# A change to a kernel

A Trainium2 kernel in Tile. Each change is traced through the code before it is run; then its result is given, and at the end why.

## The inputs

From the reference program:

~~~python
kernel_name = 'mk_cond_resid_d2_seqx_1024_8a9c8b'
def setup_inputs(seed: int = 0):
    np.random.seed(seed)
    _w = jnp.asarray
    def _rec_inputs():
        import jax
        import jax.numpy as jnp
        _rk = jax.random.key(seed)
        x = -0.000125 + 0.9999 * jax.random.normal(jax.random.fold_in(_rk, 1), (64, 256, 1024), jnp.float32)
        _lenS = 256 - jax.random.randint(jax.random.fold_in(_rk, 7), (64,), 0, max(1, 256 // 4) + 1, jnp.int32)
        _lenS2 = 256 - jax.random.randint(jax.random.fold_in(_rk, 8), (64,), 0, max(1, 256 // 4) + 1, jnp.int32)
        cond_1024 = (-0.00493535 + 1.00056 * jax.random.normal(jax.random.fold_in(_rk, 11), (64, 1024), jnp.float32))
        return x, cond_1024
    x, cond_1024 = _rec_inputs()
    def _L0_cond_setup():
        import jax, jax.numpy as jnp
        import numpy as np
        N, T, D, H = (64, 512, 1024, 1024)
        key = jax.random.key(seed)
        k1, k2, k3, k4 = jax.random.split(key, 4)
        x = jax.random.normal(k1, (N, T, D), dtype=jnp.float32)
        h0 = jax.random.normal(k2, (N, H), dtype=jnp.float32)
        Wx = jax.random.normal(k3, (D, H), dtype=jnp.float32) / np.sqrt(D)
        Wh = jax.random.normal(k4, (H, H), dtype=jnp.float32) / np.sqrt(H)
        b = jnp.zeros((H,), dtype=jnp.float32)
        return {'x': x, 'h0': h0, 'Wx': Wx, 'Wh': Wh, 'b': b}
    _L0_cond_all = _L0_cond_setup()
    _L0_cond_in = {k: v for k, v in _L0_cond_all.items() if k in ('Wx', 'Wh', 'b', )}
    del _L0_cond_all
    def _L1_cond_setup():
        import jax, jax.numpy as jnp
        import numpy as np
        INV_SQRT2 = 0.7071067811865476
        key = jax.random.key(seed)
        k1, k2, k3, k4 = jax.random.split(key, 4)
        B, N, d = (8, 4096, 1024)
        scale = 1.0 / np.sqrt(d)
        return {'v': jax.random.normal(k1, (B, N, d), dtype=jnp.float32), 'q_pool': jax.random.normal(k2, (B, d), dtype=jnp.float32), 'W1': jax.random.normal(k3, (d, d), dtype=jnp.float32) * scale, 'b1': jnp.zeros((d,), dtype=jnp.float32), 'W2': jax.random.normal(k4, (d, d), dtype=jnp.float32) * scale, 'b2': jnp.zeros((d,), dtype=jnp.float32)}
    _L1_cond_all = _L1_cond_setup()
    _L1_cond_in = {k: v for k, v in _L1_cond_all.items() if k in ('W1', 'b1', 'W2', 'b2', )}
    del _L1_cond_all
    return {
        "x": x,
        "cond_1024": cond_1024,
        "L0_cond_Wx": _L0_cond_in["Wx"],
        "L0_cond_Wh": _L0_cond_in["Wh"],
        "L0_cond_b": _L0_cond_in["b"],
        "L1_cond_W1": _L1_cond_in["W1"],
        "L1_cond_b1": _L1_cond_in["b1"],
        "L1_cond_W2": _L1_cond_in["W2"],
        "L1_cond_b2": _L1_cond_in["b2"],
    }
~~~

## The kernel

This version passes the check below.

~~~python
from contextlib import ExitStack
import numpy as np
import concourse.bacc as bacc
import concourse.bass as bass
import concourse.tile as tile
from concourse import mybir
from concourse._compat import with_exitstack
from concourse.bass_utils import run_bass_kernel_spmd
F32 = mybir.dt.float32
F32R = mybir.dt.float32r
I32 = mybir.dt.int32
BF16 = mybir.dt.bfloat16
AF = mybir.ActivationFunctionType
ALU = mybir.AluOpType
N, T, D = 64, 256, 1024
P = 128
R = 32
Q = P // R
B = D // P
G = N // R
F = D // Q
W = G * F
E = F // 2
KB = B // 2
S = 2
M = 2
NP = T // S
HALF = 512
HIGH = -(1 << 12)
UP = float(1 << 12)
DOWN = 1.0 / UP
WARM = 6
LATE = 3
AHEAD = 2
ALONE = LATE + B + 1
RINGS = 1024
BLOCK = 256
PLACE = 60
@with_exitstack
def tile_cond_resid(
    ctx: ExitStack,
    tc: tile.TileContext,
    xT: bass.AP,
    xN: bass.AP,
    condT: bass.AP,
    wx: bass.AP,
    wh: bass.AP,
    w1T: bass.AP,
    w2T: bass.AP,
    b: bass.AP,
    b1: bass.AP,
    b2: bass.AP,
    yT: bass.AP,
):
    nc = tc.nc
    const = ctx.enter_context(tc.tile_pool(name="const", bufs=1))
    wpool = ctx.enter_context(tc.tile_pool(name="weights", bufs=B))
    slabs = ctx.enter_context(tc.tile_pool(name="slabs", bufs=AHEAD + 4))
    split = ctx.enter_context(tc.tile_pool(name="split", bufs=1))
    xwpool = ctx.enter_context(tc.tile_pool(name="xw", bufs=3))
    work = ctx.enter_context(tc.tile_pool(name="work", bufs=2))
    sums = ctx.enter_context(tc.tile_pool(name="sums", bufs=1))
    dram = ctx.enter_context(tc.tile_pool(name="dram", bufs=2, space=bass.MemoryType.DRAM))
    one_pool = ctx.enter_context(tc.tile_pool(name="acc1", bufs=1, space=bass.MemoryType.PSUM))
    pairs = {}
    def slab(name: str):
        return slabs.tile([P, D], F32, tag="slab", name=name)
    def load_x(i: int):
        pairs[i] = slab(f"x{i}")
        return nc.sync.dma_start(out=pairs[i], in_=xT[i])
    def high_bits(v, name: str):
        t = split.tile([P, D], I32, tag="high", name=name)
        nc.vector.tensor_scalar(out=t, in0=v.bitcast(I32), scalar1=HIGH, scalar2=None, op0=ALU.bitwise_and)
        return t[:].bitcast(F32)
    def sums_tile(name: str):
        return wpool.tile([P, D], F32, tag="t", bufs=3 * KB // 2, name=name)
    def load_weight(k: int):
        raw = sums_tile(f"wx{k}") if k < 3 * KB // 2 else slab(f"wx{k}")
        (nc.sync if k else nc.scalar).dma_start(out=raw, in_=wx[k])
        return raw
    def split_weight(raw, k: int) -> list:
        w0 = high_bits(raw[:], f"wx_high{k}")
        three = [wpool.tile([P, D], F32R, tag=f"wx{i}", name=f"wx{i}_{k}") for i in range(3)]
        nc.scalar.copy(three[0], w0)
        nc.vector.tensor_sub(three[1], raw, w0)
        w1 = three[1][:].bitcast(F32)
        nc.vector.scalar_tensor_tensor(out=three[2], in0=w1, scalar=-UP, in1=w0, op0=ALU.mult, op1=ALU.add)
        nc.scalar.activation(three[1], w1, AF.Copy, scale=UP)
        return three
    def load_bias(v: bass.AP, pool, tag: str, name: str):
        t = pool.tile([P, G, F], F32, tag=tag, name=name)
        for q in range(Q):
            for g in range(G):
                nc.sync.dma_start(out=t[q * R : (q + 1) * R, g, :], in_=v[q : q + 1, :].broadcast_to((R, F)))
        return t[:].rearrange("p g f -> p (g f)")
    def halves(w):
        v = w[:].rearrange("p (q c e) -> p c q e", q=Q, c=2)
        return v[:, 0], v[:, 1]
    class StrassenWeight:
        def __init__(self, raw: list):
            b11, b12, b21, b22 = ([halves(v)[c] for v in raw[r * KB : (r + 1) * KB]] for r in range(2) for c in range(2))
            self.b12 = b12
            self.sides = {1: b11, 2: b21, 3: b22, 7: b12}
        def new(self, i: int, a: list, b: list) -> None:
            out = self.sides[i] = []
            for k in range(KB):
                if k % 2 == 0:
                    two = sums_tile(f"t{i}_{k}")[:].rearrange("p (k q e) -> p k q e", k=2, q=Q)
                out.append(two[:, k % 2])
                nc.vector.tensor_sub(out[k], a[k], b[k])
        def first(self) -> None:
            self.new(5, self.b12, self.sides[1])
        def second(self) -> None:
            self.new(6, self.sides[3], self.sides[5])
        def third(self) -> None:
            b = self.sides
            for k in range(KB):
                nc.vector.tensor_sub(self.b12[k], b[3][k], self.b12[k])
        def fourth(self) -> None:
            self.new(4, self.sides[2], self.sides[6])
    def strassen_product(out, a, i: int, first: bool = False) -> None:
        for k in range(KB):
            for q in range(Q):
                nc.tensor.matmul(
                    out=out[q * R : (q + 1) * R],
                    lhsT=a[:, k * R : (k + 1) * R],
                    rhs=wh_s.sides[i][k][:, q],
                    start=first and k == 0,
                    stop=k == KB - 1,
                    skip_group_check=True,
                    tile_position=(0, q * R),
                )
    def plain_product(ps, vT, w, k: int, of=None, start: bool = True, stop: bool = True) -> None:
        for g in range(G):
            col = of(g) if of else (g * B + k) * R
            for q in range(Q):
                nc.tensor.matmul(
                    out=ps[q * R : (q + 1) * R, g * F : (g + 1) * F],
                    lhsT=vT[:, col : col + R],
                    rhs=w[:, q * F : (q + 1) * F],
                    start=start and k == 0 and g == 0,
                    stop=stop and k == B - 1,
                    skip_group_check=True,
                    tile_position=(0, q * R),
                )
    def strassen_sides(hT, t: int):
        a11, a12, a21, a22 = (hT[:, i * E : (i + 1) * E] for i in range(4))
        s = sums.tile([P, 4, E], F32, tag="s", name=f"s{t}")
        nc.vector.tensor_add(s[:, 0], a21, a22)
        nc.vector.tensor_sub(s[:, 2], a11, a21)
        nc.vector.tensor_sub(s[:, 1], s[:, 0], a11)
        nc.vector.tensor_sub(s[:, 3], a12, s[:, 1])
        return {1: a11, 2: a12, 3: s[:, 3], 4: a22, 5: s[:, 0], 6: s[:, 1], 7: s[:, 2]}
    def flat(v):
        return v[:].rearrange("p i e -> p (i e)")
    def put(xw, t: int):
        acc = bank("acc", f"acc{t}")
        nc.scalar.copy(acc, flat(xw))
        return acc
    def h_product(acc, a: dict, t: int):
        m16, m57 = (bank(f"m{i}", f"m{i}_{t}") for i in (16, 57))
        m16, m5, m7 = m16[:, :E], m57[:, :E], m57[:, E : 2 * E]
        part = [acc[:, i * E : (i + 1) * E] for i in range(3)]
        y = sums.tile([P, 4, E], F32, tag="y", name=f"y{t}")
        u = sums.tile([P, E], F32, tag="u", name=f"u{t}")
        strassen_product(m16, a[1], 1, True)
        nc.scalar.copy(y[:, 0], m16)
        strassen_product(part[0], a[2], 2) if t != S else None
        strassen_product(m5, a[5], 5, True)
        strassen_product(m16, a[6], 6)
        nc.scalar.copy(u, m16)
        strassen_product(m7, a[7], 7)
        strassen_product(part[0], a[2], 2) if t == S else None
        if t == 1:
            for k in range(B - 2, B):
                gate_block(k)
        nc.vector.tensor_add(
            y[:, 1:3], m57[:, : 2 * E].rearrange("p (i e) -> p i e", i=2), u[:].unsqueeze(1).broadcast_to((P, 2, E))
        )
        nc.vector.tensor_add(y[:, 3], m7, y[:, 1])
        strassen_product(part[2], a[4], 4)
        strassen_product(part[1], a[3], 3)
        h = work.tile([P, W], F32, tag="h", bufs=1, name=f"h{t}")
        nc.vector.tensor_add(h, acc, flat(y))
        return h
    def bank(tag: str, name: str):
        return one_pool.tile([P, HALF], F32, tag=tag, name=name)
    def x_matmul(acc, v, which: int, h: int, k: int, start=False, stop=False) -> None:
        nc.tensor.matmul(
            out=acc[h],
            lhsT=v[:, k * P : (k + 1) * P],
            rhs=wx_s[k][which][:, h * HALF : (h + 1) * HALF],
            start=start and k == 0,
            stop=stop and k == B - 1,
        )
    class XWork:
        def __init__(self, i: int):
            self.i, x = i, pairs[i]
            self.high = high_bits(x[:], f"x_high{i}")
        def split(self) -> None:
            self.low()
            self.difference()
        def low(self) -> None:
            i, x = self.i, pairs[self.i]
            self.x1 = split.tile([P, D], F32R, tag="x1", name=f"x1_{i}")
            nc.vector.tensor_sub(self.x1, x, self.high)
        def difference(self) -> None:
            i = self.i
            self.x2 = split.tile([P, D], F32R, tag="x2", name=f"x2_{i}")
            nc.vector.scalar_tensor_tensor(
                out=self.x2, in0=self.high, scalar=1.0 + DOWN, in1=pairs[i], op0=ALU.mult, op1=ALU.subtract
            )
        def cast(self) -> None:
            self.x0 = split.tile([P, D], F32R, tag="x0", name=f"x0_{self.i}")
            nc.scalar.copy(self.x0, self.high)
        def begin(self) -> None:
            self.mixed = [bank(f"mixed{h}", f"mixed{h}_{self.i}") for h in range(2)]
            self.main = [bank(f"main{h}", f"main{h}_{self.i}") for h in range(2)]
        def take_mixed(self) -> None:
            self.sum = split.tile([P, D], F32, tag="sum", name=f"sum_{self.i}")
            for h in range(2):
                s = self.sum[:, h * HALF : (h + 1) * HALF]
                nc.scalar.activation(s, self.mixed[h], AF.Copy, scale=-1.0)
                nc.gpsimd.tensor_add(s, s, b_row[:, h * HALF : (h + 1) * HALF])
        def block(self, k: int) -> None:
            for h in range(2):
                x_matmul(self.main, self.x0, 0, h, k, start=True)
            for h in range(2):
                x_matmul(self.mixed, self.x2, 2, h, k, True, True)
            for h in range(2):
                x_matmul(self.main, self.x1, 1, h, k, stop=True)
        def whole(self, aligned: bool = False) -> None:
            self.begin()
            for h in range(2):
                for k in range(B):
                    x_matmul(self.mixed, self.x2, 2, h, k, True, True)
            for h in range(2):
                for k in range(B):
                    x_matmul(self.main, self.x1, 1, h, k, start=True)
            for h in range(2):
                for k in range(B):
                    if aligned and h == 1 and k == B - 2:
                        nc.tensor.addr_align(BLOCK, PLACE)
                    x_matmul(self.main, self.x0, 0, h, k, stop=True)
        def first(self) -> None:
            self.cast()
            self.begin()
            def low() -> None:
                for k in range(B):
                    x_matmul(self.main, self.x1, 1, 0, k, start=True)
            low() if self.i == 2 else None
            for h in range(2):
                for k in range(B):
                    x_matmul(self.mixed, self.x2, 2, h, k, True, True)
            self.take_mixed()
            low() if self.i > 2 else None
        def second(self) -> None:
            for k in range(B):
                x_matmul(self.main, self.x1, 1, 1, k, start=True)
            for h in range(2):
                for k in range(B):
                    x_matmul(self.main, self.x0, 0, h, k, stop=True)
        def finish(self) -> list:
            for h in range(2):
                self.finish_half(h)
            return self.relay()
        def finish_half(self, h: int) -> None:
            v = self.sum[:, h * HALF : (h + 1) * HALF]
            nc.vector.scalar_tensor_tensor(
                out=v, in0=self.main[h], scalar=1.0 + DOWN, in1=v, op0=ALU.mult, op1=ALU.add
            )
        def relay(self) -> list:
            return self.reload(self.store()[0])
        def store(self):
            d = dram.tile([P, D], F32, tag="sum_d", name=f"sum_d{self.i}")
            return d, nc.sync.dma_start(out=d, in_=self.sum)
        def reload(self, d, late: bool = False) -> list:
            d = d[:].rearrange("(s g m) (q f) -> s q m g f", s=S, g=G, q=Q)
            xw = []
            for s in range(S):
                name = f"xw{self.i * S + s}"
                if late and (self.i * S + s) % 4 == 3:
                    t = const.tile([P, 4, E], F32, tag="h0T", name=name)
                else:
                    t = xwpool.tile([P, 4, E], F32, tag="xw", name=name)
                for q in range(Q):
                    nc.sync.dma_start(
                        out=t[q * R : (q + 1) * R].rearrange("m (g c) e -> m g (c e)", g=G), in_=d[s, q]
                    )
                xw.append(t)
            return xw
    h0T = const.tile([P, W], F32, tag="h0T", name="h0T")
    b_row = const.tile([P, D], F32, tag="b_row", name="b_row")
    wx_raw = [load_weight(0)]
    pairs[0] = slab("x0")
    for part in (slice(0, 2 * P), slice(2 * P, D)):
        nc.sync.dma_start(out=pairs[0][:, part], in_=xT[0][:, part])
        if part.start == 0:
            wx_raw.append(load_weight(1))
    load_x(1)
    wx_raw += [load_weight(k) for k in range(2, B)]
    nc.sync.dma_start(out=h0T, in_=condT)
    wx_s, wh_raw = [], []
    for k in range(B):
        wh_raw.append(wpool.tile([P, D], F32, tag="wh", name=f"wh_{k}"))
        nc.sync.dma_start(out=wh_raw[k], in_=wh[k])
    b_n = load_bias(b.rearrange("o (q f) -> (o q) f", q=Q), xwpool, "xw", "b_n")
    nc.sync.dma_start(out=b_row, in_=b.broadcast_to((P, D)))
    load_x(2)
    ctx.enter_context(tc.manual_schedule(engines={mybir.EngineType.PE}))
    in_order = ExitStack()
    in_order.enter_context(tc.manual_schedule(engines={mybir.EngineType.DVE, mybir.EngineType.Activation}))
    idle = const.tile([P, W], BF16, tag="spare", name="idle")
    nc.vector.memset(idle, 0.0)
    for _ in range(WARM):
        nc.tensor.matmul(out=bank("m16", "unused"), lhsT=idle[:, :P], rhs=idle, start=True, stop=True)
    acc, acc1, gate_ps = bank("acc", "acc0"), bank("m57", "acc1_raw"), bank("gate", "gate_ps1")
    def x_block(k: int) -> None:
        for s, ps in enumerate((acc, acc1)):
            plain_product(ps, pairs[0], wx_raw[k], k, lambda g: (k * S + s) * N + g * R, stop=s == 1)
    def h_block(k: int) -> None:
        plain_product(acc, h0T, wh_raw[k], k, start=False)
    w1 = []
    def load_w1(k: int) -> None:
        w1.append(sums_tile(f"w1_{k}") if k < 3 * KB // 2 else slab(f"w1_{k}"))
        nc.sync.dma_start(out=w1[k], in_=w1T[k])
    def split_block(k: int) -> None:
        wx_s.append(split_weight(wx_raw[k], k))
    def gate_block(k: int) -> None:
        plain_product(gate_ps, h0T, w1[k], k)
    for k in range(B):
        x_block(k)
        split_block(k)
        if k == 0:
            now = XWork(1)
            now.split()
            now.cast()
            now.begin()
        if k in (3, 5):
            now.block(k // 4)
    for k in range(B):
        load_w1(k)
    for k in range(B):
        h_block(k)
    b1_n = load_bias(b1, const, "spare", "b1_n")
    def gate_hidden(z):
        tc.keep_in_program_order(nc.vector.tensor_add(z, gate_ps, z))
        s = work.tile([P, W], F32, tag="h", bufs=1, name="s1")
        nc.scalar.activation(s, z, AF.Sigmoid)
        nc.vector.tensor_mul(s, s, z)
        g1T = const.tile([P, W], F32, tag="factor", name="g1T")
        nc.vector.transpose(g1T, s)
        return g1T
    def gate_factor(z):
        nc.vector.tensor_add(z, gate_ps, z)
        nc.scalar.activation(z, z, AF.Sigmoid)
        factor = const.tile([P, W], F32, tag="factor", name="factor")
        nc.vector.transpose(factor, z)
        nc.vector.tensor_scalar_add(factor, factor, 2.0)
        return factor
    def blocks(v):
        return v[:].rearrange("p (g b m) -> p g b m", g=G, b=B)
    def x_step(t: int):
        x = pairs[t // S][:].rearrange("p (b s g m) -> p s g b m", b=B, s=S, g=G)
        return x[:, t % S]
    def of_step(x, s: int):
        return x[:].rearrange("p (b s g m) -> p s g b m", b=B, s=S, g=G)[:, s]
    def scale(x, s: int) -> None:
        nc.gpsimd.tensor_mul(of_step(x, s), of_step(x, s), blocks(factor))
    h = work.tile([P, W], F32, tag="h", bufs=1, name="h0")
    nc.vector.tensor_add(h, acc, b_n)
    kept, again, factor = [], [], None
    for t in range(ALONE):
        i, s = divmod(t, S)
        if s == 0 and t:
            xw = xw_next
        if t:
            h = h_product(acc, sides, t)
        hT = work.tile([P, W], F32, tag="hT", name=f"hT{t}")
        nc.scalar.activation(h, h, AF.Tanh)
        nc.vector.transpose(hT, h)
        sides = strassen_sides(hT, t)
        if t == 0:
            acc = bank("acc", "acc1")
            nc.vector.tensor_add(acc, acc1, b_n)
            for k in range(2, B):
                if k == B - 1:
                    for j in range(4):
                        gate_block(j)
                now.block(k)
            now.take_mixed()
            for k in range(4, B - 2):
                gate_block(k)
            later = XWork(2)
            wh_s = StrassenWeight(wh_raw)
            wh_s.first()
            wh_s.second()
            wh_s.third()
            wh_s.fourth()
            xw_next = now.finish()
            later.split()
        elif s == 0:
            acc = put(xw[1], t + 1)
            now.second()
            later = XWork(i + 2)
            later.split()
            xw_next = now.finish()
        if s == 1 and t + 1 < ALONE:
            now = later
            now.first()
            acc = put(xw_next[0], t + 1)
        if t == 1:
            in_order.close()
        if t == 2:
            g1T = gate_hidden(b1_n)
            b2_n = load_bias(b2, const, "h0T", "b2_n")
        x = pairs[i]
        if t == 0:
            hT0 = hT
        elif t == 1:
            for r, v in enumerate((hT0, hT)):
                tc.keep_in_program_order(nc.gpsimd.tensor_add(of_step(x, r), of_step(x, r), blocks(v)))
        elif t + 1 < ALONE:
            nc.gpsimd.tensor_add(of_step(x, s), of_step(x, s), blocks(hT))
        if LATE <= t < LATE + B:
            k = t - LATE
            if k == 0:
                gate_ps = bank("gate", "gate_ps2")
            w2 = slab(f"w2_{k}")
            nc.sync.dma_start(out=w2, in_=w2T[k])
            plain_product(gate_ps, g1T, w2, k)
            if k == B - 1:
                factor = gate_factor(b2_n)
        if t + 1 == ALONE:
            break
        if factor is not None:
            scale(x, s)
        elif s == S - 1:
            kept.append(dram.tile([P, D], F32, tag="kept", bufs=(LATE + B) // S, name=f"kept{i}"))
            nc.sync.dma_start(out=kept[i], in_=x)
        if s == S - 1:
            del pairs[i]
        if s == S - 1 or t + 2 == ALONE:
            load_x(i + 3)
    ctx.enter_context(
        tc.manual_schedule(
            engines={
                mybir.EngineType.DVE,
                mybir.EngineType.Activation,
                mybir.EngineType.Pool,
                mybir.EngineType.SP,
            }
        )
    )
    xws = {ALONE // S: xw_next}
    def quad(v, j: int):
        return v[:, j * E : (j + 1) * E]
    def put_part(t: int, j: int):
        part = bank(("acc", "m57", "gate")[j], f"acc{t}_{j}")[:, :E]
        nc.scalar.copy(part, xws[t // S][t % S][:, j])
        return part
    def residual(t: int, hT) -> None:
        v = x_step(t)
        nc.vector.tensor_add(v, v, blocks(hT))
    def not_ahead_of(dma, ins) -> None:
        tc.add_manual_dep(
            dma.ins,
            ins.ins.name,
            mybir.DependencyInfo(mybir.DependencyClass.Sync, mybir.DependencyReason.DATA),
            reason="transfers stay out of the products of h",
        )
    def store_y(i: int) -> None:
        nc.sync.dma_start(out=yT[i], in_=pairs.pop(i))
    groups = [M] * ((T - ALONE) // M - 2) + [(T - ALONE) % M + 2 * M]
    done = [ALONE // S - 1]
    loaded = [i + 3]
    def load_next() -> None:
        k = loaded[0] + 1
        if k > done[0] + 5:
            return
        if k < NP:
            load_x(k)
        elif k == NP:
            ends.append(slab("ends"))
            nc.sync.dma_start(out=ends[0][:, :W], in_=xN)
        loaded[0] = k
    def store_done(t: int) -> None:
        while (done[0] + 1) * S <= t + 1:
            store_y(done[0])
            done[0] += 1
    def beside_x(t: int, later, coming, scaled: list, end: int, mark):
        if later:
            d, dma = later.store()
            not_ahead_of(dma, mark)
        fresh = loaded[0] < NP
        load_next()
        if later:
            xws[later.i] = later.reload(d, True)
        now, half = coming, len(scaled) // 2
        many = now.i + 1 < NP and now.i <= end // S
        now.whole(not many)
        residual(t, hT)
        for r in scaled[: half + 1]:
            scale(pairs[r // S], r % S)
        if many:
            store_done(scaled[half])
            load_next()
        now.take_mixed()
        if mark:
            accs[:] = [put_part(t + 1, j) for j in range(3)]
        def prepare():
            if now.i + 1 == NP:
                return None
            nxt = XWork(now.i + 1)
            nxt.difference()
            nxt.low()
            return nxt
        nxt = prepare()
        if not fresh and not factors:
            x_n, factor_n = ends[0][:, :W], ends[0][:, W:]
            nc.vector.transpose(factor_n, factor)
            nc.vector.tensor_mul(x_n, x_n, factor_n)
            factors.append(factor_n)
        now.finish_half(0)
        now.finish_half(1)
        for r in scaled[half + 1 :]:
            scale(pairs[r // S], r % S)
        kept_step()
        if now.i <= end // S:
            d, _ = now.store()
            store_done(t)
            xws[now.i] = now.reload(d, True)
            if many:
                now = nxt
                now.cast()
                now.whole()
                now.take_mixed()
                nxt = prepare()
                now.finish_half(0)
                now.finish_half(1)
                return now, nxt
            return None, nxt
        store_done(t)
        return now, nxt
    again = []
    def kept_step() -> None:
        n, odd = divmod(gaps[0], 2)
        gaps[0] += 1
        def at(v, n: int):
            return v[n // S].rearrange("p (b s n) -> p s b n", b=B, s=S)[:, n % S]
        if n > S * len(kept):
            return
        if odd and again:
            v = again[0][:].rearrange("p (b g m) -> p g b m", b=B, g=G)
            nc.gpsimd.tensor_mul(v, v, blocks(factor))
        if not odd:
            if again:
                v = again.pop()[:].rearrange("p (b n) -> p b n", b=B)
                nc.sync.dma_start(out=at(yT, n - 1), in_=v)
            if n < S * len(kept):
                again.append(const.tile([P, W], F32, tag="spare", name=f"again{n}"))
                v = again[0][:].rearrange("p (b n) -> p b n", b=B)
                nc.sync.dma_start(out=v, in_=at(kept, n))
    accs = [put_part(ALONE, j) for j in range(3)]
    ends, factors, gaps = [], [], [0]
    later.cast()
    later, coming = beside_x(t, None, later, [t], t + groups[0], None)
    first = ALONE
    for t in range(ALONE, T):
        i, s = divmod(t, S)
        final = t == T - 1
        last_of_group = t == first + groups[0] - 1
        xw = xws[i][s]
        m16, m5, m7 = (bank(tag, f"{tag}_h{t}")[:, :E] for tag in ("m16", "main0", "main1"))
        y = sums.tile([P, 4, E], F32, tag="y", name=f"y{t}")
        u = sums.tile([P, E], F32, tag="u", name=f"u{t}")
        h = work.tile([P, W], F32, tag="h", bufs=1, name=f"h{t}")
        hT = None if final else work.tile([P, W], F32, tag="hT", name=f"hT{t}")
        nxt = [None] * 3
        def tanh(j: int) -> None:
            nc.scalar.activation(quad(h, j), quad(h, j), AF.Tanh)
        def transpose(j: int) -> None:
            if not final:
                nc.vector.transpose(quad(hT, j), quad(h, j))
        def put_next(j: int) -> None:
            if not last_of_group:
                nxt[j] = put_part(t + 1, j)
        def times_factor(v: slice) -> None:
            nc.vector.tensor_mul(h[:, v], h[:, v], ends[0][:, W + v.start : W + v.stop])
        def plus_x(v: slice) -> None:
            nc.vector.tensor_add(h[:, v], h[:, v], ends[0][:, v])
            nc.sync.dma_start(out=yT[i][:, W + v.start : W + v.stop], in_=h[:, v])
        strassen_product(m16, sides[1], 1, True)
        nc.scalar.copy(y[:, 0], m16)
        if t == first and coming is not None:
            coming.cast()
        strassen_product(accs[2], sides[4], 4)
        strassen_product(accs[0], sides[2], 2)
        strassen_product(m5, sides[5], 5, True)
        nc.vector.tensor_add(quad(h, 0), accs[0], y[:, 0])
        tanh(0)
        nc.vector.tensor_add(y[:, 3], m5, xw[:, 3])
        transpose(0)
        if final:
            times_factor(slice(0, E))
            plus_x(slice(0, E))
        elif t > T - 4:
            v = x_step(t - 1)
            nc.vector.tensor_mul(v, v, blocks(factor))
            store_y(i - 1) if t == T - S else None
        put_next(0)
        strassen_product(m16, sides[6], 6)
        mark = nc.scalar.copy(u, m16)
        nc.vector.tensor_add(y[:, 3], y[:, 3], u)
        nc.vector.tensor_add(y[:, 2], accs[2], u)
        put_next(2)
        strassen_product(m7, sides[7], 7, True)
        for o in (3, 2):
            nc.vector.tensor_add(quad(h, o), m7, y[:, o])
        tanh(3)
        tanh(2)
        nc.vector.tensor_add(y[:, 1], m5, u)
        transpose(3)
        strassen_product(accs[1], sides[3], 3)
        nc.vector.tensor_add(quad(h, 1), accs[1], y[:, 1])
        tanh(1)
        if final:
            times_factor(slice(F, W))
            times_factor(slice(E, F))
            plus_x(slice(E, F))
            plus_x(slice(F, W))
            break
        transpose(2)
        put_next(1)
        transpose(1)
        sides = strassen_sides(hT, t)
        accs = nxt
        if t == T - 2:
            last = slab("last")
            residual(t, hT)
            nc.vector.tensor_mul(blocks(last[:, :W]), x_step(t), blocks(factor))
            nc.sync.dma_start(out=yT[i][:, :W], in_=last[:, :W])
        elif last_of_group:
            group = range(first, t + 1)
            first = t + 1
            del groups[0]
            later, coming = beside_x(t, later, coming, list(group), t + groups[0], mark)
        else:
            residual(t, hT)
def kernel(x, cond_1024, L0_cond_Wx, L0_cond_Wh, L0_cond_b, L1_cond_W1, L1_cond_b1, L1_cond_W2, L1_cond_b2):
    def laid(a):
        return np.ascontiguousarray(np.asarray(a))
    def rows(w):
        return laid(np.asarray(w).reshape(Q, B, R, D).transpose(1, 0, 2, 3)).reshape(B, P, D)
    ins = {
        "xT": laid(np.asarray(x).reshape(N, NP, S, Q, B, R).transpose(1, 3, 5, 4, 2, 0)).reshape(NP, P, B * S * N),
        "xN": laid(np.asarray(x)[:, -1].reshape(G, R, Q, F).transpose(2, 1, 0, 3)).reshape(P, W),
        "condT": laid(np.asarray(cond_1024).reshape(G, R, Q, B, R).transpose(2, 4, 0, 3, 1)).reshape(P, W),
        "wx": rows(L0_cond_Wx),
        "wh": rows(L0_cond_Wh),
        "w1T": rows(np.asarray(L1_cond_W1).T),
        "w2T": rows(np.asarray(L1_cond_W2).T),
        "b": laid(L0_cond_b).reshape(1, D),
        "b1": laid(L1_cond_b1).reshape(Q, F),
        "b2": laid(L1_cond_b2).reshape(Q, F),
    }
    nc = bacc.Bacc("TRN2", target_bir_lowering=False, num_devices=1, dynamic_dma_scratch_size=RINGS)
    args = [nc.dram_tensor(name, a.shape, F32, kind="ExternalInput").ap() for name, a in ins.items()]
    args.append(nc.dram_tensor("yT", (NP, P, B * S * N), F32, kind="ExternalOutput").ap())
    with tile.TileContext(nc) as tc:
        tile_cond_resid(tc, *args)
    r = run_bass_kernel_spmd(nc, [ins], core_ids=[0])
    yT = r.results[0]["yT"]
    y = np.empty((G, R, NP, S, Q, B, R), np.float32)
    y[:, :, :-1] = yT[:-1].reshape(NP - 1, Q, R, B, S, G, R).transpose(5, 6, 0, 4, 1, 3, 2)
    y[:, :, -1] = yT[-1].reshape(Q, R, S, G, B, R).transpose(3, 5, 2, 0, 4, 1)
    y = y.reshape(N, T, D)
    y[:, -1] = yT[-1].reshape(Q, R, S, G, F)[:, :, 1].transpose(2, 1, 0, 3).reshape(N, D)
    return y
~~~

## The check

Each version is built for the chip and then run in the instruction-level simulator with its race detector on. The run must end, and the outputs must be finite and agree with the reference within bounds. A version can fail by a data race, a semaphore race, a deadlock, NaN or inf, wrong values, a read of memory that it has not written, or a refusal by the build. The simulator fills memory that was never written with NaN and refuses most reads of bytes that still belong to an earlier tile. Tile gives a tile its slot at its first write; tiles of one tag take their slots in the order in which the code first writes them, while other ready work may be reordered; a deadlock over slots is found when the kernel is built. The race detector takes semaphore waits and drains, with what follows from them, as order. Queue order serves between TensorE's matmuls and transposes, except in the row-tile case below; on another engine it does not order a compute instruction's write after an earlier compute instruction's read, whatever the distance. It also counts as data races, when nothing orders them, two engines on one PSUM bank and 32-partition quadrant, reads included; two matmuls from different row tiles of one tiling mode into one bank and quadrant; and two Pool instructions in which different Q7 cores both read or both write the same 16 partitions, the cores being counted from each operand's start partition. A wait on an engine's compute instruction covers its earlier compute instructions. Most reads of SBUF or PSUM bytes last written under another tensor's name are refused, padding included.

## Change 1, to the kernel above

~~~diff
--- before.py
+++ after.py
@@ -542,7 +542,14 @@
             return None, nxt
         store_done(t)
         return now, nxt
-    again = []
+    again, flows = [], [0]
+    def flow() -> None:
+        if gaps[0] <= 2 * S * len(kept) + 4 or t + M >= T:
+            return
+        n = flows[0]
+        flows[0] += 1
+        v = const.tile([P, W], F32, tag="spare", name=f"flow{n}")
+        nc.sync.dma_start(out=v, in_=wx[n % B][:, :W])
     def kept_step() -> None:
         n, odd = divmod(gaps[0], 2)
         gaps[0] += 1
@@ -594,6 +601,7 @@
         nc.scalar.copy(y[:, 0], m16)
         if t == first and coming is not None:
             coming.cast()
+        flow()
         strassen_product(accs[2], sides[4], 4)
         strassen_product(accs[0], sides[2], 2)
         strassen_product(m5, sides[5], 5, True)
@@ -609,12 +617,14 @@
             nc.vector.tensor_mul(v, v, blocks(factor))
             store_y(i - 1) if t == T - S else None
         put_next(0)
+        flow()
         strassen_product(m16, sides[6], 6)
         mark = nc.scalar.copy(u, m16)
         nc.vector.tensor_add(y[:, 3], y[:, 3], u)
         nc.vector.tensor_add(y[:, 2], accs[2], u)
         put_next(2)
         strassen_product(m7, sides[7], 7, True)
+        flow()
         for o in (3, 2):
             nc.vector.tensor_add(quad(h, o), m7, y[:, o])
         tanh(3)
~~~

### Trace

**Step 1. The diff, hunk by hunk.**
- Hunk 1: `again = []` becomes `again, flows = [], [0]`. A new closure `flow()` reads `gaps`, `kept` and `t`, takes a tile from `const` tag `"spare"` ([P, W] F32, bufs=1), and issues one SP DMA from `wx[n % B][:, :W]`.
- Hunk 2: `flow()` after `coming.cast()`.
- Hunk 3: `flow()` after `put_next(0)`.
- Hunk 4: `flow()` after `strassen_product(m7, sides[7], 7, True)`.
- No PSUM bank, explicit semaphore or compute instruction is touched.

**Step 2. Names and shapes.** W = G*F = 2*256 = 512 and D = 1024. `wx` is [8, 128, 1024], so `wx[n % B][:, :W]` is [128, 512] F32 with n % 8 in 0..7, in bounds. The destination is [128, 512] F32: equal shapes and no cast, so an SP (HWDGE) DMA may carry it. `gaps` is bound by `ends, factors, gaps = [], [], [0]` before the main loop, where `flow()` is first called. `t` is the enclosing function's loop variable; the `t` parameter of `beside_x` shadows it only there. `n` and `v` are local to `flow`.

**Step 3. Which trips issue a transfer?** ALONE = 3+8+1 = 12. `kept` grows at odd t while `factor is None`; `factor` is set at t = 10, so t = 1, 3, 5, 7, 9 give 5 entries. The guard therefore returns while `gaps[0] <= 24`. `kept_step()` runs once per `beside_x`: once before the loop, then once per group of 2. At t = 12, gaps = 1, so nothing is issued. After group 24 (t = 59), gaps = 25, so t = 60 issues flow0, flow1, flow2. A middle trip, t = 150, issues n = 270..272. The last is t = 253, since 254 + 2 >= 256 returns; 194*3 = 582 transfers in all.

**Step 4. Could a flow tile take the slot while an `again` tile is still needed?** `again` tiles share `"spare"`. Call with gaps = 20 gives n = 10, even: `v = again.pop()` is stored to `yT`, and `n < S * len(kept)` is 10 < 10, so no new tile is made. Gaps = 21 is odd with `again` empty. From gaps = 22, n = 11 > 10 returns. The last `again` access is thus traced in call 21 (end of group 20, t = 51), before flow0 at t = 60. Every earlier user (`idle`, `b1_n`, `again0..9`) precedes it in program order. Nothing is read after the flow tiles take the bytes.

**Step 5. Is flow0 ordered after that last store, and flow n+1 after flow n?** Nothing in the chip orders two DMAs on one queue; the Trainium skill's DMA page says the completion semaphore is the ordering available. Here each `const.tile(..., tag="spare")` is a new tile of a one-slot tag, so its first write waits for the release of the former tile, which depends on all that tile's accessors. For flow0 that is the store reading `again9`; for flow n+1 it is the DMA writing flow n. Tile emits those waits, so the write-after-read and write-after-write are both covered.

**Step 6. Can those waits stall SP for ever?** SP is under `manual_schedule`, so a blocked flow DMA holds everything behind it. Its wait for the slot is only for a DMA already issued by SP: flow n−1, or the store from t = 51. Those need no later instruction, since a DMA once issued does not wait on semaphores. `not_ahead_of(dma, mark)` makes later stores wait for `mark`, an Activation copy that waits for no flow tile. The added SP edges point only backward, so no cycle closes.

**Step 7. Does any reader see the flow bytes?** `v` is never read: no uninitialised or foreign-name read can occur, and the output values cannot change. A tile written without a reader occurs already with the `"unused"` bank in the warm-up; on its own terms, its release needs only its one accessor, the DMA. In DRAM, `wx` is an ExternalInput that no instruction writes, so the extra reads conflict with nothing.

**Step 8. Space and descriptors.** `"spare"` already holds F32 [P, 512], 2048 bytes per partition; no growth. 128 partitions give k = 16, eight 2 KiB rows per engine, far below 65,535 descriptors.

**Step 9. Neighbours.** The three calls sit between matmuls, DVE and Activation work, none touching `"spare"`. `addr_align` concerns the PE stream, to which the diff adds no matmul.

**Step 10. Weighing.** No fault was found. The riskiest access is flow0's write over `again9`'s slot; the same-tag release of `const.tile([P, W], F32, tag="spare", ...)` closes it, after `again.pop()` leaves no live tile. The forecast is that the version passes, with extra, unread traffic.

Verdict before the run: it passes the check (chance of passing: 93 in 100).

### Result

The version passed the check. It also gave the right result on a Trainium2 chip.

## Why change 1 passed

A near version deadlocked:

~~~text
DeadlockException: Deadlock detected!
Tile flow0_7336 (needed by I-7337, InstDMACopy from kernel.py::552) is waiting for a slot of tag 'spare' of pool 'const' (bufs=1); all of that tag's slots are held by again6_7307.
Tile sum_20_7685 (needed by I-7686, InstActivation from kernel.py::223) is waiting for a slot of tag 'sum' of pool 'split' (bufs=1); all of that tag's slots are held by sum_19_7287.
If the tiles on a line above must be live at the same time, raise bufs= for their tag or give some of them another tag.
  line 680, in kernel: with tile.TileContext(nc) as tc:
~~~

From that version to this one:

~~~diff
--- before.py
+++ after.py
@@ -545,5 +545,5 @@
     again, flows = [], [0]
     def flow() -> None:
-        if gaps[0] <= S * len(kept) + 2 or t + M >= T:
+        if gaps[0] <= 2 * S * len(kept) + 4 or t + M >= T:
             return
         n = flows[0]
~~~

The fragile place is the single `"spare"` slot of `const`. `flow()` takes it for each transfer, and `kept_step()` takes it for `again{n}`, whose life spans calls: loaded on an even call, multiplied on the next, stored by `again.pop()` on the one after. With five entries in `kept`, the last pop is the call with gaps = 20.

The guard `gaps[0] <= 2 * S * len(kept) + 4` is 24, so `flow0` is first written at gaps = 25 (t = 60), when `again9` has had its last access. Each flow tile then waits only for an earlier SP transfer.

The near version's `S * len(kept) + 2` is 12. The call with gaps = 12 makes `again6`; the next step, at gaps = 13 (t = 36), issues `flow0`. Its slot needs the store of `again6`, traced two `kept_step()` calls later, and SP runs in program order under `manual_schedule`, so that store stands behind the blocked `flow0`. The message names this pair: `flow0_7336` waits, `again6_7307` holds. `sum_20` waiting on `sum_19` is likely a consequence, since stores and reloads of `sum` also go through SP.

The deciding rule, from the message and the code: a one-slot tag cannot pass to a new tile whose first write precedes, on an ordered queue, the old tile's last access.

The trace in hindsight. The forecast was right. Step 4 decided it, with step 6: the last `again` access falls in the call with gaps = 20 at t = 51, and the first flow comes at t = 60, so every slot wait points backward on SP. The recount agrees: ALONE = 12, five kept entries, a guard of 24, flows from t = 60 to 253, 194 trips and 582 transfers. The pass settles the slot doubt of steps 5 and 6; the separate chip run gave the right result. No step rested on left-out lines.

To carry over. When a new tile shares a one-slot tag with a tile that lives across several calls, count the call in which the old tile is last accessed and check that the guard admits the new first write only after it in the order of the issuing queue. Do this with the counter's real values, since a factor of two in the guard is the whole difference here.
